# A change to a kernel

A Trainium2 kernel in raw Bass. Each change is traced through the code before it is run; then its result is given, and at the end why.

## The inputs

From the reference program:

~~~python
kernel_name = 'mk_recurrent_d2_jaxref_r8_3e0e69'
~~~

The reference program's inputs, by name, type and shape:

~~~text
L0_attn_x: float32 [8, 512, 128]
L0_attn_Wq: float32 [128, 128]
L0_attn_bq: float32 [128]
L0_attn_Wk: float32 [128, 128]
L0_attn_bk: float32 [128]
L0_attn_Wv: float32 [128, 128]
L0_attn_bv: float32 [128]
L0_attn_Wo: float32 [128, 128]
L0_attn_bo: float32 [128]
L0_ffn_ln_w: float32 [128]
L0_ffn_ln_b: float32 [128]
L0_ffn_router_w: float32 [128, 8]
L0_ffn_gate_w: float32 [8, 128, 256]
L0_ffn_up_w: float32 [8, 128, 256]
L0_ffn_down_w: float32 [8, 256, 128]
L0_ffn_sh_gate: float32 [128, 256]
L0_ffn_sh_up: float32 [128, 256]
L0_ffn_sh_down: float32 [256, 128]
L1_attn_W_in: float32 [128, 256]
L1_attn_conv_w: float32 [256, 1, 4]
L1_attn_conv_b: float32 [256]
L1_attn_W_x: float32 [256, 40]
L1_attn_W_dt: float32 [8, 256]
L1_attn_b_dt: float32 [256]
L1_attn_A_log: float32 [256, 16]
L1_attn_D: float32 [256]
L1_attn_W_out: float32 [256, 128]
L1_ffn_w_gate: int32 [384, 128]
L1_ffn_w_up: int32 [384, 128]
L1_ffn_w_down: int32 [128, 384]
~~~

## The kernel

This version passes the check below. Parts that the changes do not touch are left out, as marked.

~~~python
import concourse.bass as bass
from concourse import mybir
from contextlib import ExitStack
def attention_moe_mamba_ffn(nc, t, out):
    fp32 = mybir.dt.float32
    i32 = mybir.dt.int32
    u32 = mybir.dt.uint32
    ALU = mybir.AluOpType
    ACT = mybir.ActivationFunctionType
    X = mybir.AxisListType.X
    ds = bass.ds
    P = 128
    NB, L, D = t["x"].shape
    TPB = L // P
    NT = NB * TPB
    NE = t["router"].shape[1]
    I = t["gate"].shape[2]
    KI = I // P
    SLOT_TILES = NT + NE
    LN_EPS = 1e-5
    DI = t["W_in"].shape[1]
# ... lines 22 to 31 left out
    with ctx:
        def sb(name, shape, dt=fp32):
            return ctx.enter_context(nc.sbuf_tensor(name, shape, dt))
        def sem(name):
            return ctx.enter_context(nc.semaphore(name))
        xs_dram = nc.dram_tensor("xs_dram", [SLOT_TILES * P, D], fp32, kind="Internal").ap()
        ys_dram = nc.dram_tensor("ys_dram", [SLOT_TILES * P, D], fp32, kind="Internal").ap()
        bt_dram = nc.dram_tensor("bt_dram", [NB, NS, L], fp32, kind="Internal").ap()
        x_all = sb("x_all", [P, NT, D])
        res_all = sb("res_all", [P, NT, D])
        xnT_all = sb("xnT_all", [P, NB * L])
        nfT_all = sb("nfT_all", [P, NB * L])
        nf_all = sb("nf_all", [P, NT, D])
        vo_all = sb("vo_all", [P, NT, D])
        attn_all = sb("attn_all", [P, NT, D])
        const = sb("const", [P, t["const"].shape[1]])
        psum = ctx.enter_context(nc.psum_tensor("psum", [P, 8, 512], fp32))
        stats = sb("stats", [P, NT, 6])
# ... lines 50 to 54 left out
        W_dt = sb("W_dt", [P, DI])
        b_dt = sb("b_dt", [P, KH])
        A = sb("A", [P, KH, NS])
# ... lines 58 to 65 left out
        def sb(name, shape, dt=fp32):
            return layer0.enter_context(nc.sbuf_tensor(name, shape, dt))
# ... lines 68 to 73 left out
        Wv = sb("Wv", [P, D])
        WoT = sb("WoT", [P, D])
        Wvo = sb("Wvo", [P, D])
        vobias = sb("vobias", [P, D])
        cols = sb("cols", [P, 5])
        rows = sb("rows", [P, 3, D])
        router = sb("router", [P, NE])
        ident = const[:, 0:P]
        lower = const[:, P:2 * P]
        ones = const[:, 2 * P:3 * P]
        thr = const[:, 3 * P:3 * P + NT]
        slot_tile = const[:, 3 * P + NT:3 * P + NT + SLOT_TILES]
        eidx = const[:, 3 * P + NT + SLOT_TILES:3 * P + NT + SLOT_TILES + NE]
        bank = [psum[:, i, :] for i in range(8)]
        s_passed = sem("waits_passed")
        def alone(eng):
            eng.sem_inc(s_passed, 1)
        s_w = sem("weights_loaded")
        s_we = sem("attention_and_expert_weights_loaded")
        s_lw = sem("layer1_weights_loaded")
        s_x = [sem(f"x_loaded_{i}") for i in range(NB)]
        mean_r = sb("mean_r", [P, NT])
        rstd1 = sb("rstd1", [P, NT])
# ... lines 97 to 103 stand in the diff
            link(nc.vector.tensor_tensor(mean, me, mo, ALU.add))
            link(nc.vector.tensor_scalar(mean, mean, 0.5, None, ALU.mult))
            link(nc.vector.tensor_tensor(tmp, me, mo, ALU.subtract))
            link(nc.vector.tensor_tensor(tmp, tmp, tmp, ALU.mult))
            link(nc.vector.tensor_tensor(var, st[:, :, 2], st[:, :, 5], ALU.add))
            link(nc.vector.tensor_scalar(var, var, 1.0 / D, None, ALU.mult))
            link(nc.vector.scalar_tensor_tensor(var, tmp, 0.25, var, ALU.mult, ALU.add))
# ... lines 111 to 140 stand in the diff
                for b in range(NB):
                    sp.dma_start(x_all[:, b * TPB:(b + 1) * TPB, :],
                                 t["x"][b].rearrange("(j p) d -> p j d", p=P)).then_inc(s_x[b], 16)
                sp.wait_ge(s_w, 16 * 12)
                for dst, src in [(WqT[:, :], t["WqT"]), (WkT[:, :], t["WkT"]),
                                 (shgu[:, 0:I], t["sh_gate"]), (shgu[:, I:2 * I], t["sh_up"]),
                                 (shdown[:, :, :], t["sh_down"].rearrange("(k p) h -> p k h", p=P)),
                                 (gu[:, :, 0:I], t["gate"].rearrange("e h i -> h e i")),
                                 (gu[:, :, I:2 * I], t["up"].rearrange("e h i -> h e i")),
                                 (down[:, :, :, :], t["down"].rearrange("e (k p) h -> p e k h", p=P))]:
                    sp.dma_start(dst, src).then_inc(s_we, 16)
                sp.wait_ge(s_zero, 1)
                z4 = xs_dram.rearrange("(a p r) d -> a p (r d)", a=4, p=P)
# ... lines 154 to 159 stand in the diff
                         (router[:, :], t["router"])]
                loads += [(cols[:, i:i + 1], t[n].rearrange("(p a) -> p a", a=1))
                          for i, n in enumerate(("bq", "bk", "ln_w", "ln_b", "bv"))]
                loads += [(rows[:, i, :], t[n].rearrange("(a d) -> a d", a=1).to_broadcast([P, D]))
# ... lines 164 to 227 stand in the diff
                def link(ins):
# ... lines 229 to 348 stand in the diff
                link(nc.vector.tensor_tensor_scan(cum[:, :, :].rearrange("p e j -> p (e j)"),
                                                  cnt[:, :, :].rearrange("p e j -> p (e j)"),
                                                  cnt[:, :, :].rearrange("p e j -> p (e j)"),
                                                  0.0, ALU.add, ALU.bypass))
                link(nc.vector.tensor_tensor(slot[:, :, :], tot[:, :, None].to_broadcast([P, NE, NT]),
                                             thr[:, None, :].to_broadcast([P, NE, NT]), ALU.is_gt))
                link(nc.vector.tensor_reduce(ntile[:, :], slot[:, :, :], X, ALU.add))
                link(nc.vector.tensor_tensor_scan(tend[:, :], ntile[:, :], ntile[:, :], 0.0, ALU.add, ALU.bypass))
                link(nc.vector.tensor_tensor(base[:, :], tend[:, :], ntile[:, :], ALU.subtract))
                link(nc.vector.tensor_scalar(base[:, :], base[:, :], float(P), None, ALU.mult))
                link(nc.vector.tensor_tensor(base[:, :], base[:, :], cum[:, :, NT - 1], ALU.subtract))
# ... lines 360 to 373 left out
        with ExitStack() as ph:
            def sb3(name, shape, dt=fp32):
                return ph.enter_context(nc.sbuf_tensor(name, shape, dt))
            q_w = sb3("q_w", [P, L])
            k_w = sb3("k_w", [P, L])
            T2 = sb3("T2", [P, 2, L])
            T1 = sb3("T1", [P, 2, L])
            U = sb3("U", [P, L])
            W = sb3("W", [P, 2, L])
            PR = sb3("PR", [P, 2, L])
            PT = sb3("PT", [P, 2, TPB, P])
            wmax = sb3("wmax", [P, TPB])
            nbias = sb3("nbias", [P, TPB])
            rsum = sb3("rsum", [P, TPB])
            rinv = sb3("rinv", [P, TPB])
# ... lines 389 to 403 stand in the diff
            block = ph.enter_context(nc.Block())
            @block.gpsimd
# ... lines 406 to 426 stand in the diff
                    pe.wait_ge(S["shh"], at(b, "shh", 0))
                    nc.tensor.matmul(bank[5], WqT[:, :], xnT_all[:, ds(b * L, L)], start=True, stop=True)\
                        .then_inc(S["q_ps"], 1)
                    nc.tensor.matmul(bank[6], WkT[:, :], xnT_all[:, ds(b * L, L)], start=True, stop=True)\
                        .then_inc(S["k_ps"], 1)
                def scores(b, j):
                    if j == 0:
                        pe.wait_ge(S["q_sb"], at(b, "q_sb", 1))
                        pe.wait_ge(S["k_sb"], at(b, "k_sb", 1))
                    pe.wait_ge(S["u"], at(b, "u", j + 1 - 2))
                    nc.tensor.matmul(bank[j % 2], q_w[:, j * P:(j + 1) * P], k_w[:, :], start=True, stop=True)\
                        .then_inc(S["s_ps"], 1)
                def round_(b, more):
# ... lines 440 to 454 left out
                    def values(j):
                        w("pT_sb", j + 1)
                        if j == 0:
                            w("attn", 0)
                        for c in range(TPB):
                            ins = nc.tensor.matmul(bank[4][:, j * P:(j + 1) * P], PT[:, j % 2, c, :],
                                                   vo_all[:, ds(b * TPB + c, 1), :],
                                                   start=(c == 0), stop=(c == TPB - 1))
                        ins.then_inc(S["o_ps"], 1)
# ... lines 464 to 497 left out
            def _(act):
                def keys(b):
                    act.wait_ge(S["k_ps"], at(b, "k_ps", 1))
                    act.wait_ge(S["s_ps"], at(b, "s_ps", 0))
                    nc.scalar.activation(k_w[:, :], bank[6], ACT.Identity, bias=cols[:, 1:2]).then_inc(S["k_sb"], 1)
                def round_(b, more):
                    def w(n, c):
                        act.wait_ge(S[n], at(b, n, c))
                    def tanhs(j):
                        w("s_ps", j + 1)
                        w("u", j + 1 - 2)
                        nc.scalar.activation(T2[:, j % 2, :], bank[j % 2], ACT.Tanh, scale=0.5).then_inc(S["t2"], 1)
                        w("w", j + 1 - 2)
                        nc.scalar.activation(T1[:, j % 2, :], bank[j % 2], ACT.Tanh).then_inc(S["t1"], 1)
                    def probs(j):
# ... lines 513 to 516 left out
                        nc.scalar.activation(PR[:, j % 2, :], W[:, j % 2, :], ACT.Exp, bias=nbias[:, j:j + 1],
                                             scale=0.1, accum_out=rsum[:, j:j + 1]).then_inc(S["p"], 1)
                    def turned(j):
                        w("pT_ps", j + 1)
                        w("o_ps", j + 1 - 2)
                        nc.scalar.activation(PT[:, j % 2, :, :], bank[2 + j % 2].rearrange("p (c s) -> p c s", s=P),
                                             ACT.Copy).then_inc(S["pT_sb"], 1)
                    def shared(k):
                        w("shg_ps", k + 1)
                        w("sha", k)
                        nc.scalar.activation(sht[:, :], bank[5], ACT.Tanh, scale=0.5).then_inc(S["sht"], 1)
# ... lines 528 to 548 left out
            def _(dve):
                def attended(b):
                    dve.wait_ge(S["rinv"], at(b, "rinv", 1))
                    dve.wait_ge(S["o_ps"], at(b, "o_ps", TPB))
                    nc.vector.tensor_tensor(attn_all[:, ds(b * TPB, TPB), :],
                                            bank[4].rearrange("p (j d) -> p j d", d=D),
                                            rinv[:, :, None].to_broadcast([P, TPB, D]), ALU.mult).then_inc(S["attn"], 1)
                def queries(b):
                    dve.wait_ge(S["q_ps"], at(b, "q_ps", 1))
                    dve.wait_ge(S["s_ps"], at(b, "s_ps", 0))
                    nc.vector.tensor_scalar(q_w[:, :], bank[5], cols[:, 0:1], None, ALU.add).then_inc(S["q_sb"], 1)
                def round_(b, first, more):
                    def w(n, c):
                        dve.wait_ge(S[n], at(b, n, c))
                    def theta(j):
# ... lines 564 to 571 left out
                        nc.vector.scalar_tensor_tensor(W[:, j % 2, :], T1[:, j % 2, :], 1.5, U[:, :],
                                                       ALU.mult, ALU.add).then_inc(S["w"], 1)
                        w("w", j + 1)
                        w("nb", j + 1 - TPB)
                        nc.vector.tensor_reduce(wmax[:, j:j + 1], W[:, j % 2, :], X, ALU.max).then_inc(S["mx"], 1)
# ... lines 577 to 600 left out
                    nc.vector.tensor_tensor(res_all[:, ds(b * TPB, TPB), :], res_all[:, ds(b * TPB, TPB), :],
                                            bank[7].rearrange("p (j d) -> p j d", d=D), ALU.add).then_inc(S["res"], 1)
                    w("p", TPB)
                    w("attn", 0)
                    nc.vector.reciprocal(rinv[:, :], rsum[:, :]).then_inc(S["rinv"], 1)
# ... lines 606 to 611 left out
        with ExitStack() as ph:
            def sb4(name, shape, dt=fp32):
                return ph.enter_context(nc.sbuf_tensor(name, shape, dt))
# ... lines 615 to 624 left out
            S = {n: sem("p4_" + n) for n in names}
            s_in = [sem(f"p4_slots_loaded_{i}") for i in range(UN)]
            s_out = [sem(f"p4_slots_stored_{i}") for i in range(UN)]
            gu_flat = gu[:, :, :].rearrange("p e i -> p (e i)")
            down_flat = down[:, :, :, :].rearrange("p e k d -> p (e k d)")
            def at(r, n, c):
                return (r + 1) * names[n] + c
            def slots(dram, r, u):
                return dram[ds((r * UN + u) * P, P), :]
            block = ph.enter_context(nc.Block())
            @block.sync
            def _(sp):
                for u in range(UN):
                    sp.dma_start(xs_t[:, u, :], slots(xs_dram, 0, u)).then_inc(s_in[u], 16)
# ... lines 639 to 653 left out
                with sp.Fori(0, ROUNDS - 1) as r:
                    for u in range(UN):
                        sp.wait_ge(S["xT_ps"], at(r, "xT_ps", u + 1))
                        sp.dma_start(xs_t[:, u, :], slots(xs_dram, r + 1, u)).then_inc(s_in[u], 16)
# ... lines 658 to 665 left out
            def _(pool):
                for n, per in names.items():
                    pool.sem_inc(S[n], per)
                for u in range(UN):
                    pool.sem_inc(s_out[u], 16)
            @block.tensor
            def _(pe):
                def turn_x(r, u):
                    pe.wait_ge(s_in[u % UN], 16 * (r + u // UN + 1))
                    pe.wait_ge(S["xT"], at(r, "xT", u + 1 - 2))
                    nc.tensor.transpose(bank[u % 2][:, 0:P], xs_t[:, u % UN, :], ident).then_inc(S["xT_ps"], 1)
# ... lines 677 to 730 left out
            def _(act):
                def x_out(r, u):
                    act.wait_ge(S["xT_ps"], at(r, "xT_ps", u + 1))
                    act.wait_ge(S["gu_ps"], at(r, "gu_ps", u + 1 - 2))
                    nc.scalar.activation(xT[:, u % 2, :], bank[u % 2][:, 0:P], ACT.Copy).then_inc(S["xT"], 1)
                def tanh(r, u):
                    act.wait_ge(S["gu_ps"], at(r, "gu_ps", u + 1))
                    act.wait_ge(S["ha"], at(r, "ha", u + 1 - 2))
                    nc.scalar.activation(th[:, u % 2, :], bank[2 + u % 2][:, 0:I], ACT.Tanh, scale=0.5)\
                        .then_inc(S["th"], 1)
                x_out(0, 0)
                x_out(0, 1)
                with act.Fori(0, ROUNDS - 1) as r:
                    for u in range(UN):
                        tanh(r, u)
                        x_out(r, u + 2)
                for u in range(UN):
                    tanh(ROUNDS - 1, u)
                    if u + 2 < UN:
                        x_out(ROUNDS - 1, u + 2)
            @block.vector
            def _(dve):
                def hidden(r, u):
                    dve.wait_ge(S["th"], at(r, "th", u + 1))
                    dve.wait_ge(S["hm"], at(r, "hm", u))
                    nc.vector.scalar_tensor_tensor(ha[:, :], th[:, u % 2, :], 1.0, bank[2 + u % 2][:, 0:I],
                                                   ALU.add, ALU.mult).then_inc(S["ha"], 1)
# ... lines 758 to 781 left out
        with ExitStack() as ph:
            def sb5(name, shape, dt=fp32):
                return ph.enter_context(nc.sbuf_tensor(name, shape, dt))
            NQ = 2 * TPB
            moe_w = sb5("moe_w", [P, 2, TPB, D])
            pos_w = sb5("pos_w5", [P, 2, TPB], u32)
# ... lines 788 to 799 left out
            s_diag = sem("p5_tap_diagonals")
            s_taps = sem("p5_taps_ps")
            s_pw = [sem(f"p5_pos_ready_{i}") for i in range(2)]
            s_moe = [sem(f"p5_gathered_{i}") for i in range(2)]
            s_amin = sem("p5_A_bounded")
            s_aexp = sem("p5_A_exp")
            names = {n: 2 for n in ("gp", "gt", "gg", "sg", "x1", "xn", "xT_ps", "xT")}
            names |= {"bn": 1, "mv": 7, "var": 1, "std": 1, "rs": 1}
            S = {n: sem("p5_" + n) for n in names}
            def at(r, n, c):
                return (r + 1) * names[n] + c
            block = ph.enter_context(nc.Block())
            @block.gpsimd
            def _(pool):
                for n, per in names.items():
                    pool.sem_inc(S[n], per)
                with pool.Fori(0, NB // 2) as r:
                    for i in range(2):
                        pool.wait_ge(S["gp"], at(r, "gp", i + 1 - 2))
                        nc.gpsimd.tensor_copy(pos_w[:, i, :], pos[:, ds((r * 2 + i) * TPB, TPB)]).then_inc(s_pw[i], 1)
                        pool.wait_ge(s_pw[i], r + 1)
                        alone(pool)
                        for j in range(TPB):
                            pool.indirect_dma_start(
                                moe_w[:, i, j, :], None, ys_dram,
                                bass.IndirectOffsetOnAxis(ap=pos_w[:, i, j:j + 1], axis=0)).then_inc(s_moe[i], 16)
            @block.tensor
            def _(pe):
                pe.wait_ge(s_diag, 1)
                for h in range(KH):
                    for k in range(TAPS):
                        ins = nc.tensor.matmul(bank[2 + h][:, k * P:(k + 1) * P], ones, tapdiag[:, h, k, :],
                                               start=True, stop=True)
                ins.then_inc(s_taps, 1)
                with pe.Fori(0, NB // 2) as r:
                    for i in range(2):
                        pe.wait_ge(S["xn"], at(r, "xn", i + 1))
                        pe.wait_ge(S["xT"], at(r, "xT", i + 1 - 2))
                        for j in range(TPB):
                            ins = nc.tensor.transpose(bank[i][:, j * P:(j + 1) * P], xn1[:, i, j, :], ident)
                        ins.then_inc(S["xT_ps"], 1)
            @block.scalar
            def _(act):
                act.wait_ge(s_amin, 1)
                nc.scalar.activation(A[:, :, :], A[:, :, :], ACT.Exp).then_inc(s_aexp, 1)
                def turned(r, i):
                    act.wait_ge(S["xT_ps"], at(r, "xT_ps", i + 1))
                    nc.scalar.activation(xn1T_all[:, ds((r * 2 + i) * L, L)], bank[i], ACT.Copy).then_inc(S["xT"], 1)
                def round_(r, first):
                    for i in range(2):
                        act.wait_ge(S["gp"], at(r, "gp", i + 1))
                        act.wait_ge(S["gg"], at(r, "gg", i + 1 - 2))
                        nc.scalar.activation(gt[:, i, :], gp[:, i, :], ACT.Tanh, scale=0.5).then_inc(S["gt"], 1)
# ... lines 853 to 855 left out
                    act.wait_ge(S["var"], at(r, "var", 1))
                    act.wait_ge(S["rs"], at(r, "rs", 0))
                    nc.scalar.activation(std1[:, :], var1[:, :], ACT.Sqrt).then_inc(S["std"], 1)
# ... lines 859 to 864 left out
            def _(dve):
# ... lines 866 to 889 left out
                def norm(r):
                    dve.wait_ge(S["std"], at(r, "std", 1))
                    nc.vector.reciprocal(rs1[:, :], std1[:, :]).then_inc(S["rs"], 1)
                    dve.wait_ge(S["rs"], at(r, "rs", 1))
                    for i in range(2):
                        dve.wait_ge(S["xT_ps"], at(r, "xT_ps", i + 1 - 2))
# ... lines 896 to 899 left out
                        ins.then_inc(S["xn"], 1)
# ... lines 901 to 922 left out
                    def link(ins):
                        n[0] += 1
                        ins.then_inc(S["mv"], 1)
                        dve.wait_ge(S["mv"], at(r, "mv", n[0]))
                    mean_var(dve, link, mean1[:, :], var1[:, :], tmp1[:, :], st_w)
                    nc.vector.tensor_scalar(var1[:, :], var1[:, :], LN_EPS, None, ALU.add).then_inc(S["var"], 1)
# ... lines 929 to 946 left out
        with ExitStack() as ph:
            def sb6(name, shape, dt=fp32):
                return ph.enter_context(nc.sbuf_tensor(name, shape, dt))
            NP = NS // 2
# ... lines 951 to 955 left out
            def B_pair(q):
                half = Bbc if q < NP // 2 else Bbc2
# ... lines 958 to 989 left out
            def at(b, n, c):
                return (b + 2) * names[n] + c
# ... lines 992 to 1002 left out
            block = ph.enter_context(nc.Block())
            @block.sync
            def _(sp):
# ... lines 1006 to 1027 left out
            def _(pool):
# ... lines 1029 to 1093 left out
            def _(pe):
# ... lines 1095 to 1178 left out
            def _(act):
                act.wait_ge(s_set, 1)
                def decays(b, p, q):
                    if q == 0:
                        act.wait_ge(S["delta"], at(b, "delta", 1))
                    for h in range(KH):
                        i = 2 * q + h
                        act.wait_ge(S["scan"], at(b, "scan", i + 1 - RA))
                        for k in range(2):
                            ins = nc.scalar.activation(dA[:, i % RA, k, 1:L], delta[:, p, h, 1:L], ACT.Exp,
                                                       scale=A[:, h, 2 * q + k:2 * q + k + 1])
# ... lines 1190 to 1270 left out
            def _(dve):
# ... lines 1272 to 1372 left out
~~~

## The check

Each version is built for the chip and then run in the instruction-level simulator with its race detector on. The run must end, and the outputs must be finite and agree with the reference within bounds. A version can fail by a data race, a semaphore race, a deadlock, NaN or inf, wrong values, a read of memory that it has not written, or a refusal by the build. The simulator fills memory that was never written with NaN and refuses most reads of bytes that still belong to an earlier tile.

## Change 1, to the kernel above

~~~diff
--- before.py
+++ after.py
@@ -97,7 +97,6 @@
         rstd12 = sb("rstd12", [P, NT])
         score = sb("score", [P, NT])
         pos = sb("pos", [P, NT], u32)
-        logits = sb("logits", [P, NT, NE])
         guoff = sb("guoff", [P, SLOT_TILES], i32)
         def mean_var(dve, link, mean, var, tmp, st):
             me, mo = st[:, :, 1], st[:, :, 4]
@@ -111,30 +110,52 @@
         with ExitStack() as ph:
             def sb1(name, shape, dt=fp32):
                 return ph.enter_context(nc.sbuf_tensor(name, shape, dt))
-            var = sb1("var", [P, NT])
+            sumsq = sb1("sumsq", [P, NT])
             tmp = sb1("tmp", [P, NT])
-            std = sb1("std", [P, NT])
-            xn_w = sb1("xn_w", [P, TPB, D])
-            z_w = sb1("z_w", [P, TPB, D])
-            zw_w = sb1("zw_w", [P, TPB, D])
-            xnT_w = sb1("xnT_w", [P, L])
-            nfT_w = sb1("nfT_w", [P, L])
+            dif = sb1("dif", [P, NT])
+            std = sb1("std", [P, 2, NT])
+            eps = sb1("eps", [P, 1])
+            z_w = sb1("z_w", [P, 2, TPB, D])
             zeros = sb1("zeros", [P, SLOT_TILES * D // 4])
             bvb = sb1("bvb", [P, P])
-            names = {"xn_done": 1, "z_done": 1, "xT_ps": 1, "zT_ps": 1, "xnT_w_done": 1, "nfT_w_done": 1,
-                     "vo_ps": 1, "logit_ps": 1, "vo_done": 1, "logit_done": 1, "xnT_copied": 1,
-                     "xn_copied": 1, "nfT_copied": 1, "zw": 1, "nf": 1}
-            S = {n: sem("p1_" + n) for n in names}
+            top = sb1("top", [P, NT])
+            half = sb1("half", [P, NT])
+            eq = sb1("eq", [P, NT, NE])
+            first = sb1("first", [P, NT])
+            onehot = sb1("onehot", [P, NE, NT])
+            cnt = sb1("cnt", [P, NE, NT])
+            cum = sb1("cum", [P, NE, NT])
+            big = sb1("big", [P, SLOT_TILES, NE])
+            tot = sb1("tot", [P, NE])
+            ntile = sb1("ntile", [P, NE])
+            tend = sb1("tend", [P, NE])
+            base = sb1("base", [P, NE])
+            slot = sb1("slot", [P, NE, NT])
+            posf = sb1("posf", [P, NT])
+            exf = sb1("exf", [P, SLOT_TILES])
+            S = {n: sem("p1_" + n) for n in
+                 ("xn", "z", "xT_ps", "zT_ps", "xnT", "nfT", "vo_ps", "vo", "logit_ps", "top", "half", "score",
+                  "nf_ps", "xs")}
             s_dve = sem("p1_dve_step")
-            s_var = sem("p1_var_ready")
+            s_var = sem("p1_variance_ready")
             s_std = sem("p1_std_ready")
+            s_eps = sem("p1_eps_set")
+            s_rs = sem("p1_rstd_ready")
             s_zero = sem("p1_zeros_ready")
             s_zd = sem("p1_slots_zeroed")
+            s_ones = sem("p1_bv_ones")
             s_bvb = sem("p1_bv_broadcast")
             s_wvo = sem("p1_wvo_ps")
             s_wvo_sb = sem("p1_wvo_sb")
-            def at(b, n, c=1):
-                return (b + 1) * names[n] + c
+            s_vob = sem("p1_vo_bias_ready")
+            s_oh = sem("p2_onehot_ready")
+            s_cnt = sem("p2_counts_ps")
+            bX, bZ, bV, bN, bL = (0, 1), (2, 3), 4, (5, 7), 6
+            def tiles(b):
+                return range(b * TPB, (b + 1) * TPB)
+            def cols4(i):
+                return slice((i % TPB) * P, (i % TPB + 1) * P)
+            logit = bank[bL][:, 0:NT * NE].rearrange("p (j e) -> p j e", e=NE)
             block = ph.enter_context(nc.Block())
             @block.sync
             def _(sp):
@@ -154,6 +175,66 @@
                 for a in range(4):
                     sp.dma_start(z4[a], zeros[:, :]).then_inc(s_zd, 16)
                 sp.wait_ge(s_zd, 64)
+            @block.gpsimd
+            def _(pool):
+                nc.gpsimd.memset(eps[:, :], LN_EPS).then_inc(s_eps, 1)
+                nc.gpsimd.memset(bvb[:, :], 1.0).then_inc(s_ones, 1)
+                nc.gpsimd.memset(zeros[:, :], 0.0).then_inc(s_zero, 1)
+                nc.gpsimd.memset(W_dt[:, :], 0.0)
+                pool.wait_ge(s_ones, 1)
+                pool.wait_ge(s_w, 16 * 12)
+                nc.gpsimd.tensor_scalar(bvb[:, :], bvb[:, :], cols[:, 4:5], None, ALU.mult).then_inc(s_bvb, 1)
+            @block.tensor
+            def _(pe):
+                def turn_x(b):
+                    pe.wait_ge(S["xn"], b + 1)
+                    pe.wait_ge(S["xnT"], b + 1 - 2) if b >= 2 else None
+                    for i in tiles(b):
+                        ins = nc.tensor.transpose(bank[bX[b % 2]][:, cols4(i)], res_all[:, i, :], ident)
+                    ins.then_inc(S["xT_ps"], 1)
+                def turn_z(b):
+                    pe.wait_ge(S["z"], b + 1)
+                    pe.wait_ge(S["nfT"], b + 1 - 2) if b >= 2 else None
+                    for i in tiles(b):
+                        ins = nc.tensor.transpose(bank[bZ[b % 2]][:, cols4(i)], z_w[:, b % 2, i % TPB, :], ident)
+                    ins.then_inc(S["zT_ps"], 1)
+                def values(b):
+                    pe.wait_ge(S["xnT"], b + 1)
+                    pe.wait_ge(S["vo"], b) if b else None
+                    for i in tiles(b):
+                        ins = nc.tensor.matmul(bank[bV][:, cols4(i)], xnT_all[:, i * P:(i + 1) * P], Wvo[:, :],
+                                               start=True, stop=True)
+                    ins.then_inc(S["vo_ps"], 1)
+                def route(b):
+                    pe.wait_ge(S["nfT"], b + 1)
+                    for i in tiles(b):
+                        ins = nc.tensor.matmul(logit[:, i, :], nfT_all[:, i * P:(i + 1) * P], router[:, :],
+                                               start=True, stop=True)
+                    ins.then_inc(S["logit_ps"], 1)
+                def turn_back(b):
+                    pe.wait_ge(S["xs"], b + 1 - 2) if b >= 2 else None
+                    for i in tiles(b):
+                        ins = nc.tensor.transpose(bank[bN[b % 2]][:, cols4(i)], nfT_all[:, i * P:(i + 1) * P], ident)
+                    ins.then_inc(S["nf_ps"], 1)
+                pe.wait_ge(s_w, 16 * 12)
+                nc.tensor.matmul(bank[bN[1]][:, 0:D], Wv[:, :], WoT[:, :], start=True, stop=True)
+                pe.wait_ge(s_bvb, 1)
+                nc.tensor.matmul(bank[bV][:, 0:D], bvb[:, :], WoT[:, :], start=True, stop=True).then_inc(s_wvo, 1)
+                for b in range(NB + 1):
+                    if b < NB:
+                        turn_x(b)
+                        turn_z(b)
+                    if b == 0:
+                        pe.wait_ge(s_wvo_sb, 1)
+                        pe.wait_ge(s_vob, 1)
+                        continue
+                    values(b - 1)
+                    route(b - 1)
+                    turn_back(b - 1)
+                pe.wait_ge(s_oh, 1)
+                oh = onehot[:, :, :].rearrange("p e j -> p (e j)")
+                nc.tensor.matmul(bank[0][:, 0:NE * NT], ones, oh, start=True, stop=True)
+                nc.tensor.matmul(bank[1][:, 0:NE * NT], lower, oh, start=True, stop=True).then_inc(s_cnt, 1)
             @block.scalar
             def _(act):
                 loads = [(const[:, :], t["const"]), (Wv[:, :], t["Wv"]), (WoT[:, :], t["WoT"]),
@@ -164,64 +245,43 @@
                           for i, n in enumerate(("bo", "ln_w", "ln_b"))]
                 for dst, src in loads:
                     act.dma_start(dst, src).then_inc(s_w, 16)
+                def turned_x(b):
+                    act.wait_ge(S["xT_ps"], b + 1)
+                    nc.scalar.activation(xnT_all[:, b * L:(b + 1) * L], bank[bX[b % 2]], ACT.Copy).then_inc(S["xnT"], 1)
+                def turned_z(b):
+                    act.wait_ge(S["zT_ps"], b + 1)
+                    nc.scalar.activation(nfT_all[:, b * L:(b + 1) * L], bank[bZ[b % 2]], ACT.Identity,
+                                         bias=cols[:, 3:4], scale=cols[:, 2:3]).then_inc(S["nfT"], 1)
+                def half_scores(b):
+                    act.wait_ge(S["top"], b + 1)
+                    nc.scalar.activation(half[:, b * TPB:(b + 1) * TPB], top[:, b * TPB:(b + 1) * TPB], ACT.Tanh,
+                                         scale=0.5).then_inc(S["half"], 1)
+                def scaled(b):
+                    act.wait_ge(S["score"], b + 1)
+                    act.wait_ge(S["nf_ps"], b + 1)
+                    for i in tiles(b):
+                        ins = nc.scalar.activation(nf_all[:, i, :], bank[bN[b % 2]][:, cols4(i)], ACT.Copy,
+                                                   scale=score[:, i:i + 1])
+                    ins.then_inc(S["xs"], 1)
+                act.wait_ge(s_eps, 1)
                 act.wait_ge(s_var, 1)
-                nc.scalar.activation(std[:, :], var[:, :], ACT.Sqrt).then_inc(s_std, 1)
+                nc.scalar.activation(std[:, 0, :], sumsq[:, :], ACT.Sqrt, bias=eps[:, 0:1], scale=1.0 / D)\
+                    .then_inc(s_std, 1)
+                act.wait_ge(s_wvo, 1)
+                nc.scalar.activation(Wvo[:, :], bank[bN[1]][:, 0:D], ACT.Copy).then_inc(s_wvo_sb, 1)
                 act.wait_ge(s_var, 2)
-                nc.scalar.activation(tmp[:, :], var[:, :], ACT.Sqrt).then_inc(s_std, 1)
-                act.wait_ge(s_w, 16 * 12)
-                with act.Fori(0, NB) as b:
-                    act.wait_ge(S["xT_ps"], at(b, "xT_ps"))
-                    act.wait_ge(S["vo_ps"], at(b, "vo_ps", 0))
-                    act.wait_ge(S["xnT_copied"], at(b, "xnT_copied", 0))
-                    nc.scalar.activation(xnT_w[:, :], bank[0], ACT.Copy).then_inc(S["xnT_w_done"], 1)
-                    act.wait_ge(S["zT_ps"], at(b, "zT_ps"))
-                    act.wait_ge(S["logit_ps"], at(b, "logit_ps", 0))
-                    act.wait_ge(S["nfT_copied"], at(b, "nfT_copied", 0))
-                    nc.scalar.activation(nfT_w[:, :], bank[1], ACT.Identity, bias=cols[:, 3:4],
-                                         scale=cols[:, 2:3]).then_inc(S["nfT_w_done"], 1)
-                    act.wait_ge(S["nfT_w_done"], at(b, "nfT_w_done"))
-                    nc.scalar.activation(nfT_all[:, ds(b * L, L)], nfT_w[:, :], ACT.Copy).then_inc(S["nfT_copied"], 1)
-            @block.gpsimd
-            def _(pool):
-                nc.gpsimd.memset(zeros[:, :], 0.0).then_inc(s_zero, 1)
-                nc.gpsimd.memset(W_dt[:, :], 0.0)
-                for n, per in names.items():
-                    pool.sem_inc(S[n], per)
-                with pool.Fori(0, NB) as b:
-                    pool.wait_ge(S["xn_done"], at(b, "xn_done"))
-                    nc.gpsimd.tensor_copy(res_all[:, ds(b * TPB, TPB), :], xn_w[:, :, :]).then_inc(S["xn_copied"], 1)
-                    pool.wait_ge(S["xnT_w_done"], at(b, "xnT_w_done"))
-                    nc.gpsimd.tensor_copy(xnT_all[:, ds(b * L, L)], xnT_w[:, :]).then_inc(S["xnT_copied"], 1)
-            @block.tensor
-            def _(pe):
-                pe.wait_ge(s_w, 16 * 12)
-                nc.tensor.matmul(bank[4][:, 0:D], Wv[:, :], WoT[:, :], start=True, stop=True)
-                pe.wait_ge(s_bvb, 1)
-                nc.tensor.matmul(bank[4][:, D:2 * D], bvb[:, :], WoT[:, :], start=True, stop=True).then_inc(s_wvo, 1)
-                pe.wait_ge(s_wvo_sb, 1)
-                with pe.Fori(0, NB) as b:
-                    pe.wait_ge(S["xn_done"], at(b, "xn_done"))
-                    pe.wait_ge(S["xnT_w_done"], at(b, "xnT_w_done", 0))
-                    for j in range(TPB):
-                        ins = nc.tensor.transpose(bank[0][:, j * P:(j + 1) * P], xn_w[:, j, :], ident)
-                    ins.then_inc(S["xT_ps"], 1)
-                    pe.wait_ge(S["z_done"], at(b, "z_done"))
-                    pe.wait_ge(S["nfT_w_done"], at(b, "nfT_w_done", 0))
-                    for j in range(TPB):
-                        ins = nc.tensor.transpose(bank[1][:, j * P:(j + 1) * P], z_w[:, j, :], ident)
-                    ins.then_inc(S["zT_ps"], 1)
-                    pe.wait_ge(S["xnT_w_done"], at(b, "xnT_w_done"))
-                    pe.wait_ge(S["vo_done"], at(b, "vo_done", 0))
-                    for j in range(TPB):
-                        ins = nc.tensor.matmul(bank[2][:, j * P:(j + 1) * P], xnT_w[:, j * P:(j + 1) * P], Wvo[:, :],
-                                               start=True, stop=True)
-                    ins.then_inc(S["vo_ps"], 1)
-                    pe.wait_ge(S["nfT_w_done"], at(b, "nfT_w_done"))
-                    pe.wait_ge(S["logit_done"], at(b, "logit_done", 0))
-                    for j in range(TPB):
-                        ins = nc.tensor.matmul(bank[3][:, j * NE:(j + 1) * NE], nfT_w[:, j * P:(j + 1) * P],
-                                               router[:, :], start=True, stop=True)
-                    ins.then_inc(S["logit_ps"], 1)
+                nc.scalar.activation(std[:, 1, :], tmp[:, :], ACT.Sqrt, bias=eps[:, 0:1], scale=1.0 / D)\
+                    .then_inc(s_std, 1)
+                for b in range(NB):
+                    turned_x(b)
+                    turned_z(b)
+                    if b >= 1:
+                        half_scores(b - 1)
+                    if b >= 2:
+                        scaled(b - 2)
+                half_scores(NB - 1)
+                scaled(NB - 2)
+                scaled(NB - 1)
             @block.vector
             def _(dve):
                 n = [0]
@@ -229,120 +289,79 @@
                     n[0] += 1
                     ins.then_inc(s_dve, 1)
                     dve.wait_ge(s_dve, n[0])
+                def norms(b):
+                    dve.wait_ge(s_rs, 1)
+                    for i in tiles(b):
+                        ins = nc.vector.tensor_scalar(res_all[:, i, :], x_all[:, i, :], mean_r[:, i:i + 1],
+                                                      rstd1[:, i:i + 1], ALU.subtract, ALU.mult)
+                    ins.then_inc(S["xn"], 1)
+                def norms2(b):
+                    dve.wait_ge(s_rs, 2)
+                    dve.wait_ge(S["zT_ps"], b + 1 - 2) if b >= 2 else None
+                    for i in tiles(b):
+                        ins = nc.vector.tensor_scalar(z_w[:, b % 2, i % TPB, :], x_all[:, i, :], mean_r[:, i:i + 1],
+                                                      rstd12[:, i:i + 1], ALU.subtract, ALU.mult)
+                    ins.then_inc(S["z"], 1)
+                def values(b):
+                    dve.wait_ge(S["vo_ps"], b + 1)
+                    nc.vector.tensor_tensor(vo_all[:, b * TPB:(b + 1) * TPB, :],
+                                            bank[bV].rearrange("p (j d) -> p j d", d=D),
+                                            vobias[:, None, :].to_broadcast([P, TPB, D]), ALU.add).then_inc(S["vo"], 1)
+                def tops(b):
+                    dve.wait_ge(S["logit_ps"], b + 1)
+                    nc.vector.tensor_reduce(top[:, b * TPB:(b + 1) * TPB], logit[:, b * TPB:(b + 1) * TPB, :], X, ALU.max)\
+                        .then_inc(S["top"], 1)
+                def scores(b):
+                    dve.wait_ge(S["half"], b + 1)
+                    nc.vector.tensor_scalar(score[:, b * TPB:(b + 1) * TPB], half[:, b * TPB:(b + 1) * TPB], 0.5, 0.5,
+                                            ALU.mult, ALU.add).then_inc(S["score"], 1)
                 for b in range(NB):
                     dve.wait_ge(s_x[b], 16)
-                    for j in range(TPB):
-                        ins = nc.vector.bn_stats(stats[:, b * TPB + j, :], x_all[:, b * TPB + j, :])
+                    for i in tiles(b):
+                        ins = nc.vector.bn_stats(stats[:, i, :], x_all[:, i, :])
                 link(ins)
-                mean_var(dve, link, mean_r[:, :], var[:, :], tmp[:, :], stats)
-                nc.vector.tensor_copy(rstd12[:, :], var[:, :])
-                link(nc.vector.tensor_scalar(std[:, :], var[:, :], 1.0, None, ALU.mult))
-                link(nc.vector.tensor_scalar(var[:, :], var[:, :], LN_EPS, None, ALU.add))
-                nc.vector.tensor_copy(rstd1[:, :], var[:, :]).then_inc(s_var, 1)
+                me, mo = stats[:, :, 1], stats[:, :, 4]
+                nc.vector.tensor_tensor(dif[:, :], me, mo, ALU.subtract)
+                nc.vector.tensor_tensor(mean_r[:, :], me, mo, ALU.add)
+                link(nc.vector.tensor_tensor(sumsq[:, :], stats[:, :, 2], stats[:, :, 5], ALU.add))
+                nc.vector.tensor_scalar(mean_r[:, :], mean_r[:, :], 0.5, None, ALU.mult)
+                link(nc.vector.tensor_tensor(dif[:, :], dif[:, :], dif[:, :], ALU.mult))
+                nc.vector.scalar_tensor_tensor(sumsq[:, :], dif[:, :], 0.25 * D, sumsq[:, :], ALU.mult, ALU.add)\
+                    .then_inc(s_var, 1)
                 dve.wait_ge(s_std, 1)
-                link(nc.vector.reciprocal(rstd1[:, :], std[:, :]))
-                link(nc.vector.tensor_tensor(var[:, :], rstd1[:, :], rstd1[:, :], ALU.mult))
-                link(nc.vector.tensor_tensor(var[:, :], var[:, :], rstd12[:, :], ALU.mult))
-                nc.vector.tensor_scalar(var[:, :], var[:, :], LN_EPS, None, ALU.add).then_inc(s_var, 1)
+                nc.vector.reciprocal(rstd1[:, :], std[:, 0, :]).then_inc(s_rs, 1)
+                norms(0)
+                link(nc.vector.tensor_tensor(tmp[:, :], rstd1[:, :], rstd1[:, :], ALU.mult))
+                dve.wait_ge(s_var, 1)
+                nc.vector.tensor_tensor(tmp[:, :], tmp[:, :], sumsq[:, :], ALU.mult).then_inc(s_var, 1)
+                dve.wait_ge(s_wvo, 1)
+                nc.vector.tensor_tensor(vobias[:, :], bank[bV][:, 0:D], rows[:, 0, :], ALU.add).then_inc(s_vob, 1)
                 dve.wait_ge(s_std, 2)
-                link(nc.vector.reciprocal(tmp[:, :], tmp[:, :]))
-                link(nc.vector.tensor_tensor(rstd12[:, :], tmp[:, :], rstd1[:, :], ALU.mult))
-                dve.wait_ge(s_w, 16 * 12)
-                link(nc.vector.memset(bvb[:, :], 1.0))
-                nc.vector.tensor_scalar(bvb[:, :], bvb[:, :], cols[:, 4:5], None, ALU.mult).then_inc(s_bvb, 1)
-                dve.wait_ge(s_wvo, 1)
-                nc.vector.tensor_copy(Wvo[:, :], bank[4][:, 0:D])
-                link(nc.vector.tensor_tensor(vobias[:, :], bank[4][:, D:2 * D], rows[:, 0, :], ALU.add))
-                dve.sem_inc(s_wvo_sb, 1)
-                def norms(b):
-                    dve.wait_ge(S["xT_ps"], at(b, "xT_ps", 0))
-                    dve.wait_ge(S["xn_copied"], at(b, "xn_copied", 0))
-                    for j in range(TPB):
-                        ins = nc.vector.tensor_scalar(xn_w[:, j, :], x_all[:, ds(b * TPB + j, 1), :],
-                                                      mean_r[:, ds(b * TPB + j, 1)], rstd1[:, ds(b * TPB + j, 1)],
-                                                      ALU.subtract, ALU.mult)
-                    ins.then_inc(S["xn_done"], 1)
-                    dve.wait_ge(S["zT_ps"], at(b, "zT_ps", 0))
-                    dve.wait_ge(S["zw"], at(b, "zw", 0))
-                    for j in range(TPB):
-                        ins = nc.vector.tensor_scalar(z_w[:, j, :], x_all[:, ds(b * TPB + j, 1), :],
-                                                      mean_r[:, ds(b * TPB + j, 1)], rstd12[:, ds(b * TPB + j, 1)],
-                                                      ALU.subtract, ALU.mult)
-                    ins.then_inc(S["z_done"], 1)
-                    dve.wait_ge(S["z_done"], at(b, "z_done"))
-                    dve.wait_ge(S["nf"], at(b, "nf", 0))
-                    nc.vector.tensor_tensor(zw_w[:, :, :], z_w[:, :, :], rows[:, 1:2, :].to_broadcast([P, TPB, D]),
-                                            ALU.mult).then_inc(S["zw"], 1)
-                    dve.wait_ge(S["zw"], at(b, "zw"))
-                    nc.vector.tensor_tensor(nf_all[:, ds(b * TPB, TPB), :], zw_w[:, :, :],
-                                            rows[:, 2:3, :].to_broadcast([P, TPB, D]), ALU.add).then_inc(S["nf"], 1)
-                def values_logits(b):
-                    dve.wait_ge(S["vo_ps"], at(b, "vo_ps"))
-                    nc.vector.tensor_tensor(vo_all[:, ds(b * TPB, TPB), :],
-                                            bank[2].rearrange("p (j d) -> p j d", d=D),
-                                            vobias[:, None, :].to_broadcast([P, TPB, D]), ALU.add)\
-                        .then_inc(S["vo_done"], 1)
-                    dve.wait_ge(S["logit_ps"], at(b, "logit_ps"))
-                    nc.vector.tensor_copy(logits[:, ds(b * TPB, TPB), :],
-                                          bank[3][:, 0:TPB * NE].rearrange("p (j e) -> p j e", e=NE))\
-                        .then_inc(S["logit_done"], 1)
-                norms(0)
-                with dve.Fori(1, NB) as b:
+                link(nc.vector.reciprocal(rstd12[:, :], std[:, 1, :]))
+                nc.vector.tensor_tensor(rstd12[:, :], rstd12[:, :], rstd1[:, :], ALU.mult).then_inc(s_rs, 1)
+                norms2(0)
+                dve.wait_ge(s_vob, 1)
+                for b in range(1, NB):
                     norms(b)
-                    values_logits(b - 1)
-                values_logits(NB - 1)
-        with ExitStack() as ph:
-            def sb2(name, shape, dt=fp32):
-                return ph.enter_context(nc.sbuf_tensor(name, shape, dt))
-            top = sb2("top", [P, NT])
-            eq = sb2("eq", [P, NT, NE])
-            first = sb2("first", [P, NT])
-            onehot = sb2("onehot", [P, NE, NT])
-            cnt = sb2("cnt", [P, NE, NT])
-            cum = sb2("cum", [P, NE, NT])
-            big = sb2("big", [P, SLOT_TILES, NE])
-            tot = sb2("tot", [P, NE])
-            ntile = sb2("ntile", [P, NE])
-            tend = sb2("tend", [P, NE])
-            base = sb2("base", [P, NE])
-            slot = sb2("slot", [P, NE, NT])
-            posf = sb2("posf", [P, NT])
-            exf = sb2("exf", [P, SLOT_TILES])
-            s_oh = sem("p2_onehot_ready")
-            s_cnt = sem("p2_counts_ps")
-            s_top = sem("p2_top_ready")
-            s_tanh = sem("p2_tanh_ready")
-            s_dve2 = sem("p2_dve_step")
-            block = ph.enter_context(nc.Block())
-            @block.tensor
-            def _(pe):
-                pe.wait_ge(s_oh, 1)
-                oh = onehot[:, :, :].rearrange("p e j -> p (e j)")
-                nc.tensor.matmul(bank[0][:, 0:NE * NT], ones, oh, start=True, stop=True)
-                nc.tensor.matmul(bank[1][:, 0:NE * NT], lower, oh, start=True, stop=True).then_inc(s_cnt, 1)
-            @block.scalar
-            def _(act):
-                act.wait_ge(s_top, 1)
-                nc.scalar.activation(score[:, :], top[:, :], ACT.Tanh, scale=0.5).then_inc(s_tanh, 1)
-            @block.vector
-            def _(dve):
-                n = [0]
-                def link(ins):
-                    n[0] += 1
-                    ins.then_inc(s_dve2, 1)
-                    dve.wait_ge(s_dve2, n[0])
-                link(nc.vector.tensor_reduce(top[:, :], logits[:, :, :], X, ALU.max))
-                link(nc.vector.tensor_tensor(eq[:, :, :], logits[:, :, :],
-                                             top[:, :, None].to_broadcast([P, NT, NE]), ALU.is_equal))
-                dve.sem_inc(s_top, 1)
+                    norms2(b)
+                    if b >= 2:
+                        values(b - 2)
+                        tops(b - 2)
+                    if b >= 3:
+                        scores(b - 3)
+                for b in (NB - 2, NB - 1):
+                    values(b)
+                    tops(b)
+                    scores(b - 1)
+                dve.wait_ge(S["top"], NB)
+                link(nc.vector.tensor_tensor(eq[:, :, :], logit, top[:, :, None].to_broadcast([P, NT, NE]), ALU.is_equal))
+                scores(NB - 1)
                 link(nc.vector.tensor_tensor(eq[:, :, :], eq[:, :, :],
                                              eidx[:, None, :].to_broadcast([P, NT, NE]), ALU.mult))
                 link(nc.vector.tensor_reduce(first[:, :], eq[:, :, :], X, ALU.min))
                 link(nc.vector.tensor_tensor(onehot[:, :, :], first[:, None, :].to_broadcast([P, NE, NT]),
                                              eidx[:, :, None].to_broadcast([P, NE, NT]), ALU.is_equal))
                 dve.sem_inc(s_oh, 1)
-                dve.wait_ge(s_tanh, 1)
-                nc.vector.tensor_scalar(score[:, :], score[:, :], 0.5, 0.5, ALU.mult, ALU.add)
                 dve.wait_ge(s_cnt, 1)
                 link(nc.vector.tensor_copy(cnt[:, :, :], bank[0][:, 0:NE * NT].rearrange("p (e j) -> p e j", e=NE)))
                 link(nc.vector.tensor_reduce(tot[:, :], cnt[:, :, :], X, ALU.add))
@@ -389,15 +408,11 @@
             sht = sb3("sht", [P, L])
             sha = sb3("sha", [P, L])
             shh = sb3("shh", [P, KI, L])
-            xs_w = sb3("xs_w", [P, 2, TPB, D])
-            pos_w = sb3("pos_w", [P, 2, TPB], u32)
             names = {"q_ps": 1, "k_ps": 1, "q_sb": 1, "k_sb": 1, "s_ps": TPB, "t2": TPB, "t1": TPB, "u": TPB,
                      "w": TPB, "mx": TPB, "nb": TPB, "p": TPB, "pT_ps": TPB, "pT_sb": TPB, "o_ps": TPB,
                      "rinv": 1, "attn": 1, "shg_ps": KI, "sht": KI, "sha": KI, "shh": KI, "shd_ps": 1, "res": 1}
             S = {n: sem("p3_" + n) for n in names}
-            s_xs = [sem(f"p3_xs_ready_{i}") for i in range(2)]
-            s_pw = [sem(f"p3_pos_ready_{i}") for i in range(2)]
-            s_sc = [sem(f"p3_scattered_{i}") for i in range(2)]
+            s_sc = sem("p3_scattered")
             s_cr = sem("p3_credits_given")
             def at(b, n, c):
                 return (b + 1) * names[n] + c
@@ -406,21 +421,10 @@
             def _(pool):
                 for n, per in names.items():
                     pool.sem_inc(S[n], per)
-                with pool.Fori(0, NB // 2) as b2:
-                    for i in range(2):
-                        nc.gpsimd.tensor_copy(pos_w[:, i, :], pos[:, ds((b2 * 2 + i) * TPB, TPB)]).then_inc(s_pw[i], 1)
-                        nc.gpsimd.tensor_tensor(xs_w[:, i, :, :], nf_all[:, ds((b2 * 2 + i) * TPB, TPB), :],
-                                                score[:, ds((b2 * 2 + i) * TPB, TPB), None]
-                                                .to_broadcast([P, TPB, D]), ALU.mult).then_inc(s_xs[i], 1)
-                        pool.wait_ge(s_pw[i], b2 + 1)
-                        pool.wait_ge(s_xs[i], b2 + 1)
-                        alone(pool)
-                        for j in range(TPB):
-                            pool.indirect_dma_start(
-                                xs_dram, bass.IndirectOffsetOnAxis(ap=pos_w[:, i, j:j + 1], axis=0),
-                                xs_w[:, i, j, :], None).then_inc(s_sc[i], 16)
-                    for i in range(2):
-                        pool.wait_ge(s_sc[i], (b2 + 1) * 16 * TPB)
+                for i in range(NT):
+                    pool.indirect_dma_start(xs_dram, bass.IndirectOffsetOnAxis(ap=pos[:, i:i + 1], axis=0),
+                                            nf_all[:, i, :], None).then_inc(s_sc, 16)
+                pool.wait_ge(s_sc, NT * 16)
             @block.tensor
             def _(pe):
                 def queries_keys(b):
~~~

### Trace

1. The hunks in order.
   - Shared tensors: `logits` is dropped.
   - Phase 1 declarations: `sumsq, dif, std[2], eps, z_w[2]` replace `var` and the window tiles. The phase 2 tensors move in, the semaphores are new, and the banks are X (0,1), Z (2,3), V 4, N (5,7), L 6.
   - Pool: memsets of `eps`, `bvb`, `zeros`, `W_dt`, then the `bvb` product.
   - PE: unrolled `turn_x`, `turn_z`, `values`, `route`, `turn_back`, then the counts.
   - ACT: square roots, the `Wvo` copy, the turned copies, half scores, `scaled`.
   - DVE: new statistics, norms, values, tops, scores, then routing.
   - Phase 3: `xs_w`, `pos_w`, `s_xs` and `s_pw` are removed. The scatter reads `pos` and `nf_all` under one `s_sc`.

2. Statistics. Is the variance still right? `sumsq` is st2+st5, then plus `dif*dif*0.25*D`, which is D times the old variance. ACT takes sqrt(sumsq/D + eps). `tmp = rstd1² * sumsq`, and the second sqrt gives sqrt(var·rstd1² + eps), as before. On DVE, `link` on `sumsq` follows `dif` and `mean_r`, and `link` on `dif*dif` follows the halving. The last write of `sumsq` increments `s_var` to 1. The `rstd1` write raises `s_rs` to 1, which `norms(0)` awaits. `rstd12` raises it to 2, awaited by `norms2`. Each value is written and awaited before its read.

3. Setup operands. `eps` is guarded by `s_eps`. Pool waits `s_ones` 1 and `s_w` 192 before multiplying `bvb`, and PE waits `s_bvb`. Bank 7 gets Wv·WoT and bank 4 the bias. ACT reads bank 7 and DVE bank 4, both after `s_wvo` 1. PE waits `s_wvo_sb` and `s_vob` before `values(0)` reuses bank 4, and before `turn_back(1)` reuses bank 7. The reads of `rows` and `cols` by DVE and ACT follow `s_wvo`, itself behind PE's wait on `s_w`.

4. Double buffers. `turn_x(2)` writes bank 0 after `xnT >= 1`, that is after `turned_x(0)`. `turn_z(2)` writes bank 2 after `nfT >= 1`. `norms2(2)` rewrites `z_w[0]` after `zT_ps >= 1`. `turn_back(2)` writes bank 5 after `xs >= 1`. For bank 4, `values(1)` waits `vo >= 1`. These reuse distances match their buffer counts.

5. Can the engines wait in a circle? For a middle b, ACT's `half_scores(b-1)` needs `top >= b`, from DVE trip b+1. That trip needs `vo_ps >= b` and `logit_ps >= b`, from PE trip b, and PE trip b needs `nfT >= b`, already given by ACT trip b-1. PE `turn_back(b-1)` needs `xs >= b-2`, given by `scaled(b-3)` in ACT trip b-1, whose score comes from DVE trip b. In the tail, `scores(NB-3)` needs the half from ACT trip NB-2, and `scaled(NB-3)` then frees `turn_back(NB-1)`. The chain always steps back to earlier work, so it ends.

6. Bank 6. What orders PE's writes against DVE's reads? The writer is
   `ins = nc.tensor.matmul(logit[:, i, :], ...)` after only `pe.wait_ge(S["nfT"], b + 1)`.
   The reader is `nc.vector.tensor_reduce(top[...], logit[:, b * TPB:(b + 1) * TPB, :], X, ALU.max)` after `logit_ps >= b + 1`. The columns of different b are disjoint, but every b uses bank 6 and all 128 partitions.
   - First trips: `route(0)` raises `logit_ps` to 1. DVE trip 2 runs `values(0)` (`vo` 1), then `tops(0)`. PE trip 2 waits `vo >= 1` in `values(1)`, issues its matmuls, then `route(1)` after `nfT >= 2`.
   - Both `tops(0)` and `route(1)` are thus released by the same completion of DVE `values(0)`. PE never waits on `top`.

7. Does another wait order that pair indirectly? `nfT >= 2` rests on `z` 2, made in DVE trip 1, before `tops(0)`. `turn_back(0)` has no wait. In a middle trip, `turn_back(b-1)` before `route(b)` waits `xs >= b-2`, which covers `tops(b-3)`. `vo >= b` covers DVE work before `values(b-1)`, so `tops(b-2)` is issued earlier, and `tops(b-1)` is issued just after it. Hence `route(b)` against `tops(b-1)` is unordered for each such b. In the last trip, `route(NB-1)` needs `vo >= NB-1`, and `tops(NB-2)` follows that same `values(NB-2)`.
   The Trainium skill, under PSUM, says a TensorE write and a VectorE read of one bank and quadrant collide even at disjoint columns, and must be guarded by bank. The removed code had that guard: `pe.wait_ge(S["logit_done"], at(b, "logit_done", 0))`. The new code drops it with no substitute. A detector that compares only bytes would see no overlap here.

8. Routing tail. `eq` reads `logit` and SBUF `top` after `top >= NB`, with one PSUM input. By then `logit_ps` has reached NB, so bank 6 has no writer left. Banks 0 and 1 are rewritten for the counts after `s_oh`, which follows all turned copies. Lines 360 to 373, which write `pos`, are not printed.

9. `nf_all`. ACT writes nf·score from the transposed-back `nfT_all`, after `score >= b+1` and `nf_ps >= b+1`. The old `xs_w` held the same product. `Copy` with a `[P,1]` scale is an ACTIVATE with a pointer operand; the Trainium skill does not say that this form is barred.

10. Scatter. The removed `s_pw` and `s_xs` waits guarded copies that no longer exist. `pos` and `nf_all` were finished in the earlier block, and SP waited for zeroing with `s_zd` 64. NT transfers add 16·NT, which is exactly the awaited total, so no partial count can satisfy it.

11. Weighing. Arithmetic, waits and reuse hold elsewhere. The one fault found is bank 6: `route(b)` and `tops(b-1)` run on two engines in one bank with nothing between them, first at `route(1)` and `tops(0)`. Both are released by one event, so overlap is likely; that it is reported depends on checking by bank. The forecast is a data race of the bank-conflict kind, with a pass as the main alternative.

Verdict before the run: it fails with a data race (chance of passing: 45 in 100).

### Result

The version failed with a data race.

~~~text
PsumBankConflict: PSUM bank conflict (core 0): PE WRITE(psum) and the earlier DVE READ(psum) both use PSUM bank 6, partitions 0-31, and nothing orders them: the earlier instruction is DVE instruction #70 and engine PE is only synchronized with DVE instructions through #69.
Prior Instruction I-527 : DVE TensorReduce wait:S[p1_logit_ps]>=1 out=[dt.float32@top_set:[[32, 128], [1, 4]]] in=[dt.float32@psum_set+3072:[[4096, 128], [8, 4], [1, 8]]] op=AluOpType.max axis=AxisListType.X  update:S[p1_top]++1
Current Instruction I-145 :  PE Matmult wait:S[p1_nfT]>=2 out=[dt.float32@psum_set+3104:[[4096, 128], [1, 8]]] in=[dt.float32@router_set:[[8, 128], [1, 8]], dt.float32@nfT_all_set+512:[[4096, 128], [1, 128]]] start_tensor_calc=True stop_tensor_calc=True tile_size=(128, 128) tile_position=(0, 0) 
~~~

## Trying a fix

Step 7 found this: I-527 is `tops(0)`, DVE instruction #70, released by `p1_logit_ps` 1; I-145 is `route(1)`, released by `p1_nfT` 2. Both use bank 6, and PE is synchronized only through #69. `route(b)` has to wait for `top` to reach b.

~~~diff
--- before.py
+++ after.py
@@ -208,4 +208,5 @@
                 def route(b):
                     pe.wait_ge(S["nfT"], b + 1)
+                    pe.wait_ge(S["top"], b) if b else None
                     for i in tiles(b):
                         ins = nc.tensor.matmul(logit[:, i, :], nfT_all[:, i * P:(i + 1) * P], router[:, :],
~~~

`top` reaches b only when `tops(b-1)` has completed, so every write of bank 6 follows the previous read. The new wait closes no circle: `tops(b-1)` needs `logit_ps` at b, which `route(b-1)` gave, and `values(b-1)` before it, on which PE already waits. The increment to b + 1 comes after `route(b)`. The other banks keep a wait in each direction. What remains is a hidden fault in the later statistics, routing or scatter, and unprinted lines. Chance of passing: 86 in 100.

The patched version passed the check.

The pass confirms that the wait on `top` orders bank 6 and that no circle arises in the simulator; the patched version was not run on a chip. The patch cures the fault. It gives up the overlap of `route(b)` with `tops(b-1)`, which one bank cannot allow anyway, and keeps the rest of the change. The printed code shows no second place that needs the wait.

## Why change 1 failed

The deciding rule is in the message and on the Trainium skill's PSUM page: two engines must not touch one bank and quadrant at once, even at disjoint columns. Before the change `pe.wait_ge(S["logit_done"], at(b, "logit_done", 0))` kept it. By that page an overlap on the chip brings `PSUM_COLLISION`, status 1004 and mostly wrong data for the reader. How often they would overlap is not known.

The trace in hindsight. The forecast of a data race was right. Steps 6 and 7 decided it, with the missing wait on `top` and the removed guard.

Step 6 is false in "released by the same completion of DVE `values(0)`", and step 11 repeats it with "released by one event". The message shows `tops(0)` waiting on `p1_logit_ps` >= 1, with only queue order behind `values(0)`; PE awaits `vo` >= 1 and then `nfT` >= 2. The missing order stands regardless.

The result answers step 7's remark on a detector that compares only bytes: this one checks by bank. Step 8 left open the omitted lines that write `pos`, and step 10 rested on them. The pass of the patched version settles those lines, the scaled copy of step 9 and the scatter for the simulator only.

To carry over. When a change gathers per-iteration matmul outputs into disjoint columns of one PSUM bank, check that TensorE's next write is ordered after the other engine's previous read of that bank wherever the two share a 32-partition quadrant. A wait for an instruction that the other engine issued before that read does not order it.
